# A change to a kernel

A Trainium2 kernel in Tile for eight cores. Each change is traced through the code before it is run; then its result is given, and at the end why.

## The kernel

This version passes the check below. Parts that the changes do not touch are left out, as marked.

~~~python
import ml_dtypes
import numpy as np
import concourse.bass as bass
import concourse.tile as tile
from concourse import mybir
F32 = mybir.dt.float32
BF16 = mybir.dt.bfloat16
ALU = mybir.AluOpType
ACT = mybir.ActivationFunctionType
L = 6
H = 16
T = 256
HB = 34
W = T + HB
NK = T + 33
EPS_LN = 1e-5
INNER = 341
RG = [list(range(8))]
def input_shard_spec():
    return {}
def _tables():
    f = np.arange(32)
# ... lines 23 to 25 left out
    def tab(t, sign):
        t = np.asarray(t, np.float64)
        ang = t[None, :] * inv[:, None]
        s = sc[:, None] ** (sign * (t - 111.0)[None, :] / 16.0)
        r = np.stack([np.cos(ang) * s, -np.sin(ang) * s, np.sin(ang) * s], 1)
        return np.tile(r, (4, 1, 1))
# ... lines 32 to 34 left out
def _masks():
    m = np.zeros((2, 32, 128), np.float32)
    i = np.arange(32)[:, None]
    a = np.arange(64)[None, :]
    m[:, :, 0:64] = np.where((a >= i) & (a <= i + 32), 0.0, -1e30)
    m[0, 0, 64:96] = -1e30
    return np.tile(m, (1, 4, 1))
# ... lines 42 to 45 left out
    def tab(t, sign):
        t = np.asarray(t, np.float64)[:, None]
        s = sc[None, :] ** (sign * (t - 48.0) / 16.0)
        return np.stack([np.cos(t * inv) * s, np.sin(t * inv) * s], 1)
# ... lines 50 to 73 left out
    for cc in range(8):
# ... lines 75 to 88 left out
def kernel(tc, ins, outs):
# ... lines 90 to 93 left out
    with es:
        cp = es.enter_context(tc.tile_pool(name="cp", bufs=1))
        e2 = contextlib.ExitStack()
        wk = e2.enter_context(tc.tile_pool(name="wk", bufs=2))
        wk3 = e2.enter_context(tc.tile_pool(name="wk3", bufs=3))
        ps = e2.enter_context(tc.tile_pool(name="ps", bufs=1, space=bass.MemoryType.PSUM))
        def bankA():
            return ps.tile([128, 512], F32, name="bankA", bufs=2)
        def bankM():
            return ps.tile([128, 512], F32, name="bankM", bufs=2)
        bS = ps.tile([128, 2, 512], F32, name="bS")
        bO = ps.tile([128, 2, 512], F32, name="bO")
        V = nc.vector
        class _Act:
            def __init__(self):
                self.pre = None
                self.seen = []
            def _dep(self, inst, to):
                tc.add_manual_dep(inst.ins, to.ins.name, mybir.DependencyInfo(mybir.DependencyClass.NoSync, mybir.DependencyReason.DATA), reason="function set order")
            def load(self, name):
                p = nc.scalar.preload_act_table_set(name)
                for i in self.seen:
                    self._dep(p, i)
                self.pre, self.seen = p, []
            def _run(self, i, func=None):
                if func in (ACT.Square, ACT.Identity, ACT.Copy):
                    return i
                if self.pre is not None:
                    self._dep(i, self.pre)
                self.seen.append(i)
                return i
            def activation(self, **kw):
                return self._run(nc.scalar.activation(**kw), kw["func"])
            def copy(self, **kw):
                return self._run(nc.scalar.copy(**kw), ACT.Copy)
        S = _Act()
        G = nc.gpsimd
        MM = nc.tensor.matmul
        pid = nc.partition_id()
        half = pid % 2
        slot = (pid // 2) * 2
        x4 = cp.tile([128, 4, 128], BF16, name="x4")
# ... lines 136 to 140 left out
        cbf = cp.tile([128, cn.shape[1]], BF16, name="cbf")
        nc.scalar.dma_start(out=cbf[:], in_=cdram[:, :])
        def C(n):
            o, w = co[n]
            return cbf[:, o:o + w]
        ident = C("ident")
        b32 = C("b32")
        den = C("den")
        ti, te = C("ti"), C("te")
        hmask = C("hmask").rearrange("p (g m) -> p g m", g=8)
        def load(name, shape, ap, eng=None):
            t = cp.tile(shape, BF16, name=name)
            (eng or nc.sync).dma_start(out=t[:], in_=ap)
            return t
        cvec = load("cvec", [128, 1], ins["L0_c"][bass.ds(pid // 2, 1), :].rearrange("o p -> p o"), nc.gpsimd)
        wmod = load("wmod", [128, 768], ins["L0_wmod"][:, :], nc.scalar)
        wa = cp.tile([128, 4, 128], BF16, name="wa")
# ... lines 158 to 160 left out
        rows4 = cp.tile([4, 128], BF16, name="rows4")
        for j, n in enumerate(("bq", "bk", "bv", "bo")):
            nc.sync.dma_start(out=rows4[j:j + 1, :], in_=ins["L0_attn_" + n].rearrange("(o p) -> o p", o=1))
        bvrow = load("bvrow", [1, 128], ins["L0_attn_bv"].rearrange("(o p) -> o p", o=1))
        md = nc.inline_tensor(_masks().astype(ml_dtypes.bfloat16))
        mask = cp.tile([128, 128], BF16, name="mask")
        nc.gpsimd.dma_start(out=mask[:], in_=md[bass.ds(half, 1), :, :].rearrange("o p q -> p (o q)"))
        fl = np.zeros((2, 128, 1), np.float32)
        fl[1] = 1.0
        fd = nc.inline_tensor(fl)
        flag = cp.tile([128, 1], F32, name="flag")
        nc.gpsimd.dma_start(out=flag[:], in_=fd[bass.ds(half, 1), :, :].rearrange("o p q -> p (o q)"))
        r6 = cp.tile([6, 128 * 3 + 682], BF16, name="r6")
        o = 0
        ro = {}
        for n, w in (("ln_g", 128), ("ln_b", 128), ("b2", 128), ("b1", 682)):
            nc.sync.dma_start(out=r6[:, o:o + w], in_=ins["L0_ffn_" + n][:, :])
            ro[n] = o
            o += w
        qs6 = cp.tile([6, 2, 64], BF16, name="qs6")
        for qk, n in enumerate(("q_scale", "k_scale")):
            nc.sync.dma_start(out=qs6[:, qk, :], in_=ins["L0_ffn_" + n][:, :])
        td = nc.inline_tensor(_tables())
        tabf = cp.tile([128, 6 * 256 + 3 * 37], F32, name="tabf")
        wqkv = cp.tile([128, L, 3072], BF16, name="wqkv")
        wo = cp.tile([128, L, 8, 128], BF16, name="wo")
        w1 = cp.tile([128, L, 682], BF16, name="w1")
        w2 = cp.tile([128, L, 3, 128], BF16, name="w2")
        for l in range(L):
            nc.sync.dma_start(out=wqkv[:, l, :], in_=ins["L0_ffn_Wqkv"][l])
            if l == 0:
                nc.sync.dma_start(out=tabf[:], in_=td[:, :])
            nc.sync.dma_start(out=w1[:, l, :], in_=ins["L0_ffn_W1"][l])
            nc.sync.dma_start(out=wo[:, l], in_=ins["L0_ffn_Wo"][l].rearrange("(c r) d -> r c d", r=128))
            nc.sync.dma_start(out=w2[:, l, 0:2, :], in_=ins["L0_ffn_W2"][l, 0:256].rearrange("(c r) d -> r c d", r=128))
            nc.sync.dma_start(out=w2[0:85, l, 2, :], in_=ins["L0_ffn_W2"][l, 256:341])
        tab = tabf[:, 0:1536].rearrange("p (a b) -> p a b", a=6)
        tabh = tabf[:, 1536:].rearrange("p (a b) -> p a b", a=3)
        Vz = [cp.tile([128, 4, 1024], BF16, name="Vz0")]
        epsc = cp.tile([128, 1], F32, name="epsc")
        V.memset(epsc[:], EPS_LN)
        tiny = cp.tile([128, 1], F32, name="tiny")
        V.memset(tiny[:], 2.0 ** -64)
        SET = "natural_log_exp_and_others"
        S.load(SET)
        def modulation(cvec, T_, mps):
            c0 = T_([128, 1], F32, "mc0")
            V.tensor_scalar(out=c0[:], in0=cvec[:], scalar1=-80.0, scalar2=None, op0=ALU.max)
            th = T_([128, 1], F32, "th")
            nc.scalar.activation(out=th[:], in_=c0[:], func=ACT.Exp, scale=-1.0)
            th1 = T_([128, 1], F32, "th1")
            V.tensor_scalar(out=th1[:], in0=th[:], scalar1=1.0, scalar2=None, op0=ALU.add)
            th2 = T_([128, 1], F32, "th2")
            V.reciprocal(out=th2[:], in_=th1[:])
            sc_ = T_([128, 1], BF16, "sc_")
            V.tensor_tensor(out=sc_[:], in0=th2[:], in1=cvec[:], op=ALU.mult)
            for j in range(6):
                MM(mps[:, j:j + 1], lhsT=wmod[:, j * 128:(j + 1) * 128], rhs=sc_[:], start=True, stop=True)
            mod = T_([128, 6], F32, "mod")
            V.tensor_copy(out=mod[:], in_=mps[:, 0:6])
            modp = T_([128, 6], F32, "modp")
            V.tensor_scalar(out=modp[:], in0=mod[:], scalar1=1.0, scalar2=None, op0=ALU.add)
            gsg = T_([128, 6], F32, "gsg")
            V.tensor_scalar(out=gsg[:], in0=mod[:], scalar1=0.0, scalar2=2.0, op0=ALU.is_ge, op1=ALU.mult)
            gab = T_([128, 6], F32, "gab")
            V.scalar_tensor_tensor(out=gab[:], in0=mod[:], scalar=-1.0, in1=mod[:], op0=ALU.mult, op1=ALU.max)
            V.tensor_scalar(out=gab[:], in0=gab[:], scalar1=0.25, scalar2=None, op0=ALU.max)
            gg = T_([128, 6], F32, "gg")
            V.scalar_tensor_tensor(out=gg[:], in0=gsg[:], scalar=-1.0, in1=gab[:], op0=ALU.add, op1=ALU.mult)
            return mod, modp, gg
        mod, modp, gg = modulation(cvec, lambda sh, dt, n: cp.tile(sh, dt, name=n), bankA())
        sa, ca, ga = mod[:, 0:1], modp[:, 1:2], gg[:, 2:3]
        sb, cb, gb = mod[:, 3:4], modp[:, 4:5], gg[:, 5:6]
        hT = cp.tile([128, 512], BF16, name="hT")
        xT = cp.tile([128, W], F32, name="xT")
        ph = bankA()
        px = bankA()
        mv = cp.tile([128, 4, V.BN_AGGR_DIM], F32, name="mv")
        lg = cp.tile([128, 4], F32, name="lg")
        rs = cp.tile([128, 4], F32, name="rs")
        for j in range(4):
            sn = wk.tile([128, V.BN_STATS_DIM], F32, name="sn")
            V.bn_stats(out=sn[:], in_=x4[:, j, :])
            V.bn_aggr(out=mv[:, j, :], in_=sn[:])
        S.activation(out=lg[:], in_=mv[:, :, 1], func=ACT.Ln, bias=epsc[:])
        S.activation(out=rs[:], in_=lg[:], func=ACT.Exp, scale=-0.5)
        for j in range(4):
            xn = wk.tile([128, 128], BF16, name="xn")
            V.tensor_scalar(out=xn[:], in0=x4[:, j, :], scalar1=mv[:, j, 0:1], scalar2=rs[:, j:j + 1], op0=ALU.subtract, op1=ALU.mult)
            MM(ph[:, j * 128:(j + 1) * 128], lhsT=xn[:], rhs=ident, start=True, stop=True)
            MM(px[:, j * 128:(j + 1) * 128], lhsT=x4[:, j, :], rhs=ident, start=True, stop=True)
        S.activation(out=hT[:], in_=ph[:], func=ACT.Identity, scale=ca, bias=sa)
        wps = bankA()
        for j in range(4):
            MM(wps[:, j * 128:(j + 1) * 128], lhsT=wa[:, j, :], rhs=ident, start=True, stop=True)
        wT = cp.tile([128, 4, 128], BF16, name="wT")
        V.tensor_copy(out=wT[:], in_=wps[:].rearrange("p (a b) -> p a b", a=4))
        aps_ = bankM()
        MM(aps_[:, 0:4], lhsT=rows4[:], rhs=ident[0:4, 0:4], start=True, stop=True)
        veca = cp.tile([128, 4], F32, name="veca")
        V.tensor_copy(out=veca[:], in_=aps_[:, 0:4])
        onesr = cp.tile([1, 128], BF16, name="onesr")
        V.memset(onesr[:], 1.0)
        MM(aps_[:, 128:256], lhsT=onesr[:], rhs=bvrow[:], start=True, stop=True)
        bvr = cp.tile([128, 128], F32, name="bvr")
        V.tensor_copy(out=bvr[:], in_=aps_[:, 128:256])
        gbo = cp.tile([128, 1], F32, name="gbo")
        V.tensor_tensor(out=gbo[:], in0=veca[:, 3:4], in1=ga, op=ALU.mult)
        V.tensor_scalar(out=xT[:], in0=px[:, 222:512], scalar1=gbo[:], scalar2=None, op0=ALU.add)
        big = wk.tile([128, 8192], BF16, name="big", bufs=1)
        wbd = big[:, 4096:5120].rearrange("p (a b) -> p a b", a=16)
        bmask = C("bmask")
        V.tensor_tensor(out=wbd, in0=wrf[:].unsqueeze(1).to_broadcast([128, 16, 64]),
                        in1=bmask.unsqueeze(2).to_broadcast([128, 16, 64]), op=ALU.mult)
        wbf = big[:, 4096:5120]
        kps = bankA()
        MM(kps[:], lhsT=wT[:, 1, :], rhs=hT[:], start=True, stop=True)
        kT = cp.tile([128, 512], BF16, name="kT")
        V.tensor_scalar(out=kT[:], in0=kps[:], scalar1=veca[:, 1:2], scalar2=None, op0=ALU.add)
        ksq = cp.tile([128, 512], BF16, name="ksq")
        S.activation(out=ksq[:], in_=kps[:], func=ACT.Square, bias=veca[:, 1:2])
        eps_ = bankM()
        for j in range(4):
            MM(eps_[:, j * 16:(j + 1) * 16], lhsT=ksq[:, j * 128:(j + 1) * 128], rhs=bmask, start=True, stop=True)
        va = cp.tile([128, 4, 144], BF16, name="va")
        S.activation(out=va[:, :, 128:144], in_=eps_[:, 0:64].rearrange("p (a b) -> p a b", a=4), func=ACT.Exp, scale=-0.5)
        vp = bankA()
        for j in range(4):
            MM(vp[:, j * 128:(j + 1) * 128], lhsT=hT[:, j * 128:(j + 1) * 128], rhs=wT[:, 2, :], start=True, stop=True)
        vt = cp.tile([128, 4, 128], BF16, name="vt")
        V.tensor_tensor(out=vt[:], in0=vp[:].rearrange("p (a b) -> p a b", a=4), in1=bvr[:].unsqueeze(1).to_broadcast([128, 4, 128]), op=ALU.add)
        V.tensor_tensor(out=va[:, :, 0:128].rearrange("p a (h d) -> p a h d", h=16), in0=vt[:].rearrange("p a (h d) -> p a h d", h=16),
                        in1=va[:, :, 128:144].unsqueeze(3).to_broadcast([128, 4, 16, 8]), op=ALU.mult)
        alpha = big[:, 0:4096].rearrange("p (a b) -> p a b", a=4)
        for j in range(4):
            for hh in range(2):
                lp = bankM()
                MM(lp[:], lhsT=kT[:, j * 128:(j + 1) * 128], rhs=wbf[:, hh * 512:(hh + 1) * 512], start=True, stop=True)
                S.activation(out=alpha[:, j, hh * 512:(hh + 1) * 512], in_=lp[:], func=ACT.Exp)
        qps = bankA()
        MM(qps[:, 0:W], lhsT=wT[:, 0, :], rhs=hT[:, 222:512], start=True, stop=True)
        qT = cp.tile([128, W], BF16, name="qT")
        V.tensor_scalar(out=qT[:], in0=qps[:, 0:W], scalar1=veca[:, 0:1], scalar2=None, op0=ALU.add)
        vps = bankA()
        col = 0
        place = {}
# ... lines 307 to 310 left out
        CH = [(0, 128), (128, 128), (256, 85)]
# ... lines 312 to 317 left out
        vec = cp.tile([128, col], F32, name="vec")
        b1c = place["b1", 0, 0]
        V.tensor_copy(out=vec[:, 0:b1c], in_=vps[:, 0:b1c])
        lnb16 = cp.tile([128, 6], BF16, name="lnb16")
        V.tensor_copy(out=lnb16[:], in_=vps[:, place["ln_b"]:place["ln_b"] + 6])
        def b1v(t):
            return t[:, b1c:b1c + 36].rearrange("p (a c l) -> p a c l", a=2, c=3)
# ... lines 325 to 327 left out
        qr6 = cp.tile([6, 2, 2, 4, 32], BF16, name="qr6")
# ... lines 329 to 334 left out
        scal = cp.tile([128, L, 2, 2], F32, name="scal")
        V.tensor_copy(out=scal[:], in_=sps[:, 0:24].rearrange("p (k x l) -> p l k x", k=2, x=2))
        def vcol(key, l):
            return vec[:, place[key] + l: place[key] + l + 1]
        D = cp.tile([128, 8], F32, name="D")
        Db = cp.tile([128, 8], BF16, name="Db")
        nbd = big[:, 6144:7168].rearrange("p (a b) -> p a b", a=8)
        dbd = big[:, 7168:8192].rearrange("p (a b) -> p a b", a=8)
        phi = wk.tile([128, 8, W], BF16, name="phi", tag="KR")
# ... lines 344 to 354 left out
        V.tensor_copy(out=Db[:], in_=D[:])
# ... lines 356 to 364 left out
        rza = cp.tile([128, 1], F32, name="rza")
        V.reciprocal(out=rza[:], in_=za[:, 0:1])
        zfs = cp.tile([128, W], F32, name="zfs")
        V.tensor_scalar(out=rza[:], in0=rza[:], scalar1=2.0 ** -24, scalar2=None, op0=ALU.mult)
        V.tensor_scalar(out=zfs[:], in0=zf[:, 0:W], scalar1=1e-6 * 2.0 ** -24, scalar2=None, op0=ALU.mult)
        V.scalar_tensor_tensor(out=zfs[:], in0=dn[:, 0:W], scalar=rza[:], in1=zfs[:], op0=ALU.mult, op1=ALU.add)
        S.activation(out=zfs[:], in_=zfs[:], func=ACT.Ln)
        rdn = cp.tile([128, W], F32, name="rdn")
        S.activation(out=rdn[:], in_=zfs[:], func=ACT.Exp, scale=-1.0)
        ctx = cp.tile([128, W], BF16, name="ctx")
        V.scalar_tensor_tensor(out=ctx[:], in0=nm[:, 0:W], scalar=rza[:], in1=rdn[:], op0=ALU.mult, op1=ALU.mult)
        op_ = bankA()
        MM(op_[:, 0:W], lhsT=wT[:, 3, :], rhs=ctx[:], start=True, stop=True)
        AXX = mybir.AxisListType.X
        def chk_a():
            w2s = cp.tile([128, 64], BF16, name="w2s")
# ... lines 381 to 383 left out
            mxs = cp.tile([128, 3], F32, name="mxs")
            V.memset(mxs[:], 0.0)
            V.tensor_reduce(out=mxs[:, 0:1], in_=va[:, :, 128:144], axis=mybir.AxisListType.XY, op=ALU.min)
            V.tensor_reduce(out=mxs[0:64, 1:2], in_=wn[0:64, 0:16], axis=AXX, op=ALU.max)
            V.tensor_reduce(out=mxs[:, 2:3], in_=zfc[:], axis=AXX, op=ALU.max, apply_absolute_value=True)
            ok = cp.tile([128, 1], F32, name="ok")
            V.tensor_scalar(out=ok[:], in0=mxs[:, 0:1], scalar1=9e-27, scalar2=None, op0=ALU.is_ge)
            V.scalar_tensor_tensor(out=ok[:], in0=mxs[:, 1:2], scalar=53.0, in1=ok[:], op0=ALU.is_le, op1=ALU.mult)
            V.scalar_tensor_tensor(out=ok[:], in0=mxs[:, 2:3], scalar=42.6, in1=ok[:], op0=ALU.is_le, op1=ALU.mult)
            V.scalar_tensor_tensor(out=ok[:], in0=zac[:], scalar=1e9, in1=ok[:], op0=ALU.is_le, op1=ALU.mult)
            V.scalar_tensor_tensor(out=ok[:], in0=zac[:], scalar=1e-9, in1=ok[:], op0=ALU.is_ge, op1=ALU.mult)
            return ok
        zfc = cp.tile([128, W], F32, name="zfc")
        S.activation(out=zfc[:], in_=zf[:, 0:W], func=ACT.Ln, scale=2.0 ** -24)
        zac = cp.tile([128, 1], F32, name="zac")
        V.tensor_copy(out=zac[:], in_=za[:, 0:1])
        x1b = cp.tile([128, W], BF16, name="x1b")
        V.scalar_tensor_tensor(out=x1b[:], in0=op_[:, 0:W], scalar=ga, in1=xT[:], op0=ALU.mult, op1=ALU.add)
        x1 = cp.tile([128, W], F32, name="x1")
        V.scalar_tensor_tensor(out=x1[:], in0=op_[:, 0:W], scalar=ga, in1=xT[:], op0=ALU.mult, op1=ALU.add)
        def lnorm(src, src_bf, n, out_fn):
            cps = bankM()
            MM(cps[:, 0:n], lhsT=C("cen"), rhs=src_bf, start=True, stop=True)
            mp = cps if n <= 256 else bankA()
            MM(mp[:, 512 - n:512], lhsT=C("mean"), rhs=src_bf, start=True, stop=True)
            sq = wk.tile([128, W], BF16, name="sqln")
            S.activation(out=sq[:, 0:n], in_=cps[:, 0:n], func=ACT.Square)
            xc = wk.tile([128, W], F32, name="xc", bufs=1)
            V.tensor_tensor(out=xc[:, 0:n], in0=src, in1=mp[:, 512 - n:512], op=ALU.subtract)
            MM(cps[:, 0:n], lhsT=C("mean"), rhs=sq[:, 0:n], start=True, stop=True)
            S.activation(out=cps[:, 0:n], in_=cps[:, 0:n], func=ACT.Ln, bias=epsc[:])
            rstd = wk.tile([128, W], F32, name="rstd", bufs=1)
            S.activation(out=rstd[:, 0:n], in_=cps[:, 0:n], func=ACT.Exp, scale=-0.5)
            out_fn(xc[:, 0:n], rstd[:, 0:n])
        ysh = cp.tile([128, T + 1], F32, name="ysh")
        ysb = wk.tile([128, W], BF16, name="ysb")
        V.memset(ysh[0:64, T:T + 1], 0.0)
        V.memset(ysb[0:64, W - 1:W], 0.0)
        sbf = cp.tile([128, 1], F32, name="sbf")
        V.tensor_tensor(out=sbf[:], in0=flag[:], in1=sb, op=ALU.mult)
        def fin0(xc, rstd):
            t_ = wk.tile([128, W], F32, name="t_", bufs=1)
            V.scalar_tensor_tensor(out=t_[:], in0=xc, scalar=cb, in1=rstd, op0=ALU.mult, op1=ALU.mult)
            V.tensor_scalar(out=ysb[0:64, 33:W - 1], in0=t_[0:64, HB:W], scalar1=sb[0:64], scalar2=None, op0=ALU.add)
            V.tensor_scalar(out=ysb[64:128, HB:W], in0=t_[64:128, HB:W], scalar1=sb[64:128], scalar2=None, op0=ALU.add)
            V.tensor_scalar(out=t_[:, 0:HB], in0=t_[:, 0:HB], scalar1=flag[:], scalar2=sbf[:], op0=ALU.mult, op1=ALU.add)
            G.tensor_copy(out=ysb[0:64, 0:33], in_=t_[0:64, 1:HB])
            G.tensor_copy(out=ysb[64:128, 0:HB], in_=t_[64:128, 0:HB])
            S.activation(out=ysh[0:64, 0:T], in_=t_[0:64, HB:W], func=ACT.Identity, bias=sb[0:64])
            S.activation(out=ysh[64:128, 1:T + 1], in_=t_[64:128, HB:W], func=ACT.Identity, bias=sb[64:128])
        lnorm(x1[:], x1b[:], W, fin0)
        b1f = cp.tile([128, 36], F32, name="b1f")
        def b1prep(l):
            bp = bankM()
            for part in range(2):
                for ci, (c0, cw) in enumerate(CH):
                    k = part * 3 + ci
                    MM(bp[0:cw, k:k + 1], lhsT=w1[:, l, part * INNER + c0: part * INNER + c0 + cw], rhs=lnb16[:, l:l + 1], start=True, stop=True)
            bo_ = b1f[:, l * 6:l * 6 + 6].rearrange("p (a c) -> p a c", a=2)
            bi_ = bp[:, 0:6].rearrange("p (a c) -> p a c", a=2)
            V.tensor_tensor(out=bo_[:, :, 0:2], in0=bi_[:, :, 0:2], in1=b1v(vec)[:, :, 0:2, l], op=ALU.add)
            V.tensor_tensor(out=bo_[0:85, :, 2], in0=bi_[0:85, :, 2], in1=b1v(vec)[0:85, :, 2, l], op=ALU.add)
        GSET = "gelu_and_others"
        Vz.append(cp.tile([128, 4, 1024], BF16, name="Vz1"))
        st = [dict() for _ in range(L + 1)]
        st[0]["ysb"] = ysb
        x1g = cp.tile([128, T], F32, name="x1g")
        gb2 = cp.tile([128, 1], F32, name="gb2")
        xo = cp.tile([128, T], BF16, name="xo")
        mine = [cp.tile([128, 264], BF16, name="mine0"), cp.tile([128, 128], BF16, name="mine1")]
        every = [None, None]
        def finish(c, fin):
            t0, n = FC[c]
            V.scalar_tensor_tensor(out=xo[:, t0:t0 + n], in0=fin, scalar=gb, in1=x1g[:, t0:t0 + n], op0=ALU.mult, op1=ALU.add)
            tp = bankM()
            m = mine[c]
            if c == 0:
                MM(tp[:, 0:128], lhsT=xo[:, 0:128], rhs=ident, start=True, stop=True)
                MM(tp[0:1, 128:256], lhsT=xo[:, 128:129], rhs=ident, start=True, stop=True)
                V.tensor_copy(out=m[:, 0:128], in_=tp[:, 0:128])
                V.tensor_copy(out=m[0:1, 128:256], in_=tp[0:1, 128:256])
            else:
                MM(tp[0:127, 0:128], lhsT=xo[:, 129:256], rhs=ident, start=True, stop=True)
                V.tensor_copy(out=m[0:127, :], in_=tp[0:127, 0:128])
            w = 264 - 136 * c
            ev = wk.tile([128, 8, w], BF16, name="ev", tag="KR")
            every[c] = ev
            with tc.collective(replica_groups=RG, shared_outs=[ev[:]], sems=1) as cc:
                (recv,) = cc.sems
                inc = cc.remote_dma_broadcast_einops(ev[:], m[:], remote_sem=recv, repeat="R p f -> S p R f")
                cc.wait_inc(recv, inc, acquire=[ev[:]])
            od = out.rearrange("b s d -> (b s) d").rearrange("(r t) d -> t r d", r=8)
            if c == 0:
                nc.sync.dma_start(out=od[0:128], in_=ev[:, :, 0:128])
                nc.scalar.dma_start(out=od[128:129], in_=ev[0:1, :, 128:256])
            else:
                nc.sync.dma_start(out=od[129:256], in_=ev[0:127])
        def prep(l):
            E = V if l == 0 else G
            wp = wk.tile([128, 2, 4, 2, 128], BF16, name="wp")
            tl = wk.tile([128, 2, 4, 256], BF16, name="tl")
            th_ = wk.tile([128, 4, 37], BF16, name="th_")
            for qk in (1, 0):
                for X in range(2):
                    E.tensor_copy(out=wp[:, qk, :, X, :].rearrange("p g (h f) -> p g h f", h=4),
                                  in_=wqkv[:, l, qk * 1024:(qk + 1) * 1024].rearrange("p (g h x f) -> p g h x f", g=4, h=4, x=2)[:, :, :, X, :])
            for qk in (1, 0):
                sX = scal[:, l, qk, :].unsqueeze(2)
                sR = scal[:, l, qk, ::-1].unsqueeze(2)
                G.tensor_tensor(out=tl[:, qk, 0:2, :], in0=tab[:, qk * 3:qk * 3 + 1, :].to_broadcast([128, 2, 256]), in1=sX.to_broadcast([128, 2, 256]), op=ALU.mult)
                G.tensor_tensor(out=tl[:, qk, 2:4, :], in0=tab[:, qk * 3 + 1:qk * 3 + 3, :], in1=sR.to_broadcast([128, 2, 256]), op=ALU.mult)
                h0, hn = (0, 35) if qk else (35, 2)
                G.tensor_tensor(out=th_[:, 0:2, h0:h0 + hn], in0=tabh[:, 0:1, h0:h0 + hn].to_broadcast([128, 2, hn]), in1=sX.to_broadcast([128, 2, hn]), op=ALU.mult)
                G.tensor_tensor(out=th_[:, 2:4, h0:h0 + hn], in0=tabh[:, 1:3, h0:h0 + hn], in1=sR.to_broadcast([128, 2, hn]), op=ALU.mult)
            d = st[l]
            d["wp"], d["tl"], d["th"] = wp, tl, th_
            d["KR"] = wk.tile([128, 4, 2, NK], BF16, name="KR", tag="KR")
            d["QR"] = wk.tile([128, 4, 2, T], BF16, name="QR")
        TC = [(2, 128), (130, 126)]
        FC = [(0, 129), (129, 127)]
        def QK(l, c, gp, qk):
            d = st[l]
            t0, n = TC[c]
            pa = bankA()
            pv = pa[:].rearrange("p (x t) -> p x t", x=2)[:, :, 0:2 * n]
            for gi in range(2):
                for X in range(2):
                    MM(pv[:, X, gi * n:(gi + 1) * n], lhsT=d["wp"][:, qk, gp * 2 + gi, X, :], rhs=d["ysb"][:, 33 + t0:33 + t0 + n], start=True, stop=True)
            raw = wk3.tile([128, 2, 256], BF16, name="raw")
            S.copy(out=raw[:, :, 0:2 * n], in_=pv)
            sq = wk3.tile([128, 2, 256], BF16, name="sq")
            V.tensor_tensor(out=sq[:, :, 0:2 * n], in0=raw[:, :, 0:2 * n], in1=raw[:, :, 0:2 * n], op=ALU.mult)
            nps = bankM()
            nv = nps[:, 0:2 * n]
            for X in range(2):
                MM(nv, lhsT=b32, rhs=sq[:, X, 0:2 * n], start=(X == 0), stop=(X == 1))
            S.activation(out=nv, in_=nv, func=ACT.Ln, scale=2.0 ** 24, bias=tiny[:])
            rr = wk3.tile([128, 256], BF16, name="rr")
            S.activation(out=rr[:, 0:2 * n], in_=nv, func=ACT.Exp, scale=-0.5)
            V.tensor_scalar(out=rr[:, 0:2 * n], in0=rr[:, 0:2 * n], scalar1=1e12 * 2.0 ** -12, scalar2=None, op0=ALU.min)
            p1 = wk3.tile([128, 2, 256], BF16, name="p1")
            p2 = wk3.tile([128, 2, 256], BF16, name="p2")
            def v4(t):
                return t[:, :, 0:2 * n].rearrange("p x (g t) -> p x g t", g=2)
            dst = d["KR"][:, gp * 2:gp * 2 + 2, :, 33 + t0:33 + t0 + n] if qk else d["QR"][:, gp * 2:gp * 2 + 2, :, t0:t0 + n]
            tb = d["tl"][:, qk, :, t0:t0 + n]
            (G if qk else V).tensor_tensor(out=v4(p1), in0=v4(raw), in1=tb[:, 0:2, :].unsqueeze(2).to_broadcast([128, 2, 2, n]), op=ALU.mult)
            V.tensor_tensor(out=v4(p2), in0=v4(raw[:, ::-1, :]), in1=tb[:, 2:4, :].unsqueeze(2).to_broadcast([128, 2, 2, n]), op=ALU.mult)
            V.tensor_tensor(out=p2[:, :, 0:2 * n], in0=p1[:, :, 0:2 * n], in1=p2[:, :, 0:2 * n], op=ALU.add)
            V.tensor_tensor(out=dst.rearrange("p g x t -> p x g t"), in0=v4(p2),
                            in1=rr[:, 0:2 * n].rearrange("p (g t) -> p g t", g=2).unsqueeze(1).to_broadcast([128, 2, 2, n]), op=ALU.mult)
        def VV(l, b, hh, eng):
            pv = bankA()
            for par in range(2):
                k0 = 1 + 32 * (2 * b + par)
                MM(pv[par * 64:par * 64 + 64, :], lhsT=st[l]["ysb"][:, k0:k0 + 64], rhs=wqkv[:, l, 2048 + hh * 512:2048 + (hh + 1) * 512],
                   start=True, stop=True, tile_position=(0, par * 64))
            dst = Vz[l % 2][:, b, hh * 512:(hh + 1) * 512]
            if eng:
                V.tensor_copy(out=dst, in_=pv[:])
            else:
                S.copy(out=dst, in_=pv[:])
        def HL(l):
            d = st[l]
            yb = d["ysb"]
            ph_ = bankA()
            for c in range(8):
                MM(ph_[:, c * 37:c * 37 + 35], lhsT=d["wp"][:, 1, c // 2, c % 2, :], rhs=yb[:, 0:35], start=True, stop=True)
                MM(ph_[:, c * 37 + 35:c * 37 + 37], lhsT=d["wp"][:, 0, c // 2, c % 2, :], rhs=yb[:, 33:35], start=True, stop=True)
            pv = ph_[:, 0:296].rearrange("p (g x t) -> p g x t", g=4, x=2)
            sqh = wk.tile([128, 4, 2, 37], BF16, name="sqh")
# ... lines 555 to 559 left out
            lnh = wk.tile([128, 4, 37], F32, name="lnh")
            S.activation(out=lnh[:], in_=nv, func=ACT.Ln, scale=2.0 ** 24, bias=tiny[:])
            rh = wk.tile([128, 4, 37], BF16, name="rh")
            S.activation(out=rh[:], in_=lnh[:], func=ACT.Exp, scale=-0.5)
            kh = wk.tile([128, 4, 2, 37], BF16, name="kh")
            for X in range(2):
                V.scalar_tensor_tensor(out=kh[:, :, X, :], in0=rh[:], scalar=1e12 * 2.0 ** -12, in1=pv[:, :, X, :], op0=ALU.min, op1=ALU.mult)
            h1 = wk.tile([128, 4, 2, 37], BF16, name="h1")
            h2 = wk.tile([128, 4, 2, 37], BF16, name="h2")
            V.tensor_tensor(out=h1[:], in0=kh[:], in1=d["th"][:, 0:2, :].unsqueeze(1).to_broadcast([128, 4, 2, 37]), op=ALU.mult)
            V.tensor_tensor(out=h2[:], in0=kh[:, :, ::-1, :], in1=d["th"][:, 2:4, :].unsqueeze(1).to_broadcast([128, 4, 2, 37]), op=ALU.mult)
            V.tensor_tensor(out=d["KR"][:, :, :, 0:35], in0=h1[:, :, :, 0:35], in1=h2[:, :, :, 0:35], op=ALU.add)
            V.tensor_tensor(out=d["QR"][:, :, :, 0:2], in0=h1[:, :, :, 35:37], in1=h2[:, :, :, 35:37], op=ALU.add)
        def AS(l, c, gp, pr):
# ... lines 574 to 576 left out
            for par in range(2):
                for e in range(2):
# ... lines 579 to 581 left out
                    if last is not None:
                        tc.add_manual_dep(m_.ins, last.ins.name, mybir.DependencyInfo(mybir.DependencyClass.NoSync, mybir.DependencyReason.DATA), reason="bank flags")
            if c == 0:
                for e in range(2):
                    r = slice((2 * pr + e) * 32, (2 * pr + e) * 32 + 32)
                    MM(bS[0:64, e, h0:h0 + 128], lhsT=mask[r, 64:128], rhs=te[r, :], start=False, stop=False, skip_group_check=True, tile_position=((2 * pr + e) * 32, 0))
            for gi in range(2):
                for j in range(2):
                    for X in range(2):
                        for par in range(2):
                            for e in range(2):
# ... lines 593 to 595 left out
                                o_ = h0 + gi * 64 + j * 32
                                m_ = MM(bS[par * 64:par * 64 + 64, e, o_:o_ + 32], lhsT=d["KR"][r, gp * 2 + gi, X, 1 + t0:65 + t0],
                                        rhs=d["QR"][r, gp * 2 + gi, X, t0:32 + t0], start=False, stop=(X == 1), skip_group_check=True, tile_position=(hp * 32, par * 64))
            st[0]["lastS"] = m_
            pt = wk3.tile([128, 2, 128], BF16, name="pt")
            S.activation(out=pt[:], in_=bS[:, :, h0:h0 + 128], func=ACT.Exp, scale=8.0)
            d["pt", c, gp, pr] = pt
        def AR(l, c, gp, pr):
            d = st[l]
            pt = d["pt", c, gp, pr]
            if gp == 0 and pr == 0:
                d["on", c] = wk.tile([128, 2, 4, 128], BF16, name="on")
            h0 = pr * 256
            for par in range(2):
                for e in range(2):
                    MM(bO[e * 64:e * 64 + 64, par, h0 + 128:h0 + 256], lhsT=den[par * 64:par * 64 + 64, 0:64], rhs=pt[par * 64:par * 64 + 64, e, :],
                       start=True, stop=True, tile_position=(par * 64, e * 64))
            for gi in range(2):
                for j in range(2):
                    for par in range(2):
                        for e in range(2):
                            hd = (gp * 2 + gi) * 4 + pr * 2 + e
                            o_ = gi * 64 + j * 32
                            MM(bO[e * 64:e * 64 + 64, par, h0 + o_:h0 + o_ + 32], lhsT=Vz[l % 2][par * 64:par * 64 + 64, 2 * c + j, hd * 64:hd * 64 + 64],
                               rhs=pt[par * 64:par * 64 + 64, e, o_:o_ + 32], start=True, stop=True, tile_position=(par * 64, e * 64))
            dn_ = bO[:, :, h0 + 128:h0 + 256]
            u = l * 8 + c * 4 + gp * 2 + pr
            for e in range(2):
                m_ = MM(bS[:, e, 128 + 2 * u:130 + 2 * u], lhsT=pt[:, e, :], rhs=C("sel"), start=True, stop=True, skip_group_check=True)
                tc.add_manual_dep(m_.ins, st[0]["lastS"].ins.name, mybir.DependencyInfo(mybir.DependencyClass.NoSync, mybir.DependencyReason.DATA), reason="bank flags")
            st[0]["lastS"] = m_
            S.activation(out=dn_, in_=dn_, func=ACT.Ln)
            rd = wk.tile([128, 2, 128], BF16, name="rd")
            S.activation(out=rd[:], in_=dn_, func=ACT.Exp, scale=-1.0)
            V.tensor_tensor(out=d["on", c][:, pr, gp * 2:gp * 2 + 2, :].rearrange("p g (j r t) -> p r (g j) t", j=2, r=2),
                            in0=bO[:, :, h0:h0 + 128].rearrange("p r (g t) -> p r g t", g=4),
                            in1=rd[:].rearrange("p r (g t) -> p r g t", g=4), op=ALU.mult)
        def FFa(l, c):
# ... lines 634 to 636 left out
            on = d["on", c]
            ap_ = bankM()
            for k in range(8):
                MM(ap_[:, 0:n], lhsT=wo[:, l, k, :], rhs=on[:, k % 2, k // 2, :], start=(k == 0), stop=(k == 7))
# ... lines 641 to 643 left out
            if c == 1:
                mx = wk.tile([128, 16], BF16, name="mx")
                G.memset(mx[:], 0.0)
                G.tensor_copy(out=mx[64:128, 0:1], in_=ysh[64:128, 256:257])
                mr = wk.tile([128, 8, 16], BF16, name="mr")
                with tc.collective(replica_groups=RG, shared_outs=[mr[:]], sems=1) as cc:
                    (recv,) = cc.sems
                    inc = cc.remote_dma_broadcast_einops(mr[:], mx[:], remote_sem=recv, repeat="R p f -> S p R f")
                    cc.wait_inc(recv, inc, acquire=[mr[:]])
                G.tensor_scalar(out=ysh[64:128, 0:1], in0=mr[64:128, bass.ds(slot, 1), 0:1].rearrange("p o f -> p (o f)"), scalar1=flag[64:128], scalar2=None, op0=ALU.mult)
            f0, fn = FC[c]
            y2 = wk.tile([128, 129], BF16, name="y2")
            V.tensor_copy(out=y2[:, 0:fn], in_=ysh[:, f0:f0 + fn])
            if l == L - 1 and c == 0:
                mm = wk.tile([128, 2], F32, name="mm")
                dall = bS[:, :, 128:128 + 16 * L]
                V.tensor_reduce(out=mm[:, 0:1], in_=dall, axis=mybir.AxisListType.XY, op=ALU.max)
                V.tensor_reduce(out=mm[:, 1:2], in_=dall, axis=mybir.AxisListType.XY, op=ALU.min)
                V.scalar_tensor_tensor(out=okA[:], in0=mm[:, 0:1], scalar=2.0 ** 60, in1=okA[:], op0=ALU.is_le, op1=ALU.mult)
                V.scalar_tensor_tensor(out=okA[:], in0=mm[:, 1:2], scalar=2.0 ** -60, in1=okA[:], op0=ALU.is_ge, op1=ALU.mult)
                V.tensor_scalar(out=mine[0][:, 256:257], in0=okA[:], scalar1=-1.0, scalar2=1.0, op0=ALU.mult, op1=ALU.add)
            if l == L - 1:
                tl_ = slice(f0, f0 + fn)
                V.scalar_tensor_tensor(out=x1g[0:64, tl_], in0=ysh[0:64, tl_], scalar=gb[0:64], in1=x1g[0:64, tl_], op0=ALU.mult, op1=ALU.add)
                V.scalar_tensor_tensor(out=x1g[64:128, tl_], in0=ysh[64:128, f0 + 1:f0 + fn + 1], scalar=gb[64:128], in1=x1g[64:128, tl_], op0=ALU.mult, op1=ALU.add)
            xh = wk.tile([128, 129], BF16, name="xhf")
            d["xh", c] = xh
            def fin1(xc, rstd):
                V.scalar_tensor_tensor(out=xh[:, 0:fn], in0=xc, scalar=vcol("ln_g", l), in1=rstd, op0=ALU.mult, op1=ALU.mult)
            lnorm(ysh[:, f0:f0 + fn], y2[:, 0:fn], fn, fin1)
        def FFb(l, c):
            d = st[l]
            t0, n = FC[c]
            xh = d["xh", c]
            S.load(GSET)
            pg = bankA()
            pa = bankA()
            for ci, (c0, cw) in enumerate(CH):
                MM(pg[0:cw, ci * n:(ci + 1) * n], lhsT=w1[:, l, INNER + c0:INNER + c0 + cw], rhs=xh[:, 0:n], start=True, stop=True)
            for ci, (c0, cw) in enumerate(CH):
                MM(pa[0:cw, ci * n:(ci + 1) * n], lhsT=w1[:, l, c0:c0 + cw], rhs=xh[:, 0:n], start=True, stop=True)
            ags = []
            for ci, (c0, cw) in enumerate(CH):
                ge = wk3.tile([128, 129], F32, name="ge")
                S.activation(out=ge[0:cw, 0:n], in_=pg[0:cw, ci * n:(ci + 1) * n], func=ACT.Gelu, bias=b1f[0:cw, l * 6 + 3 + ci:l * 6 + 4 + ci])
                ag = wk3.tile([128, 129], BF16, name="ag")
                V.scalar_tensor_tensor(out=ag[0:cw, 0:n], in0=pa[0:cw, ci * n:(ci + 1) * n], scalar=b1f[0:cw, l * 6 + ci:l * 6 + 1 + ci], in1=ge[0:cw, 0:n], op0=ALU.add, op1=ALU.mult)
                ags.append(ag)
            fin = bankM()[:, 0:n]
            for ci, (c0, cw) in enumerate(CH):
                MM(fin, lhsT=w2[0:cw, l, ci, :], rhs=ags[ci][0:cw, 0:n], start=(ci == 0), stop=(ci == 2))
            if l < L - 1 or c == 1:
                S.load(SET)
            if l == L - 1:
                finish(c, fin)
                return
            b2c = vcol("b2", l)
            V.scalar_tensor_tensor(out=ysh[64:128, t0 + 1:t0 + n + 1], in0=fin[64:128, :], scalar=b2c[64:128], in1=ysh[64:128, t0 + 1:t0 + n + 1], op0=ALU.add, op1=ALU.add)
            V.scalar_tensor_tensor(out=ysh[0:64, t0:t0 + n], in0=fin[0:64, :], scalar=b2c[0:64], in1=ysh[0:64, t0:t0 + n], op0=ALU.add, op1=ALU.add)
            if c == 1:
                st[l + 1]["ysb"] = wk.tile([128, W], BF16, name="ysb")
            yb = st[l + 1]["ysb"]
            if c == 0:
                V.tensor_copy(out=yb[:, 34:163], in_=ysh[:, 1:130])
                G.tensor_copy(out=yb[0:64, 33:34], in_=ysh[0:64, 0:1])
            else:
                V.tensor_copy(out=yb[:, 163:290], in_=ysh[:, 130:257])
                hr = wk.tile([128, 8, 34], BF16, name="hr")
                d["hr"] = hr
                with tc.collective(replica_groups=RG, shared_outs=[hr[:]], sems=1) as cc:
                    (recv,) = cc.sems
                    inc = cc.remote_dma_broadcast_einops(hr[:], yb[:, 256:290], remote_sem=recv, repeat="R p f -> S p R f")
                    cc.wait_inc(recv, inc, acquire=[hr[:]])
                hsl = hr[:, bass.ds(slot, 1), :].rearrange("p o f -> p (o f)")
                G.tensor_scalar(out=yb[:, 0:33], in0=hsl[:, 0:33], scalar1=flag[:], scalar2=None, op0=ALU.mult)
                G.tensor_scalar(out=yb[64:128, 33:34], in0=hsl[64:128, 33:34], scalar1=flag[64:128], scalar2=None, op0=ALU.mult)
        prep(0)
        V.tensor_tensor(out=gb2[:], in0=gb, in1=vcol("b2", L - 1), op=ALU.mult)
        G.tensor_scalar(out=x1g[:], in0=x1[:, HB:W], scalar1=gb2[:], scalar2=None, op0=ALU.add)
        G.memset(mine[0][:], 0.0)
        G.memset(mine[1][:], 0.0)
        for qk in (1, 0):
            QK(0, 1, 0, qk)
        QK(0, 1, 1, 1)
        QK(0, 1, 1, 0)
        VV(0, 3, 0, 0)
        VV(0, 3, 1, 1)
        for l in range(L):
            nx = l + 1 < L
            QK(l, 0, 0, 1)
            QK(l, 0, 0, 0)
            VV(l, 2, 0, 0)
            VV(l, 2, 1, 0)
# ... lines 737 to 760 left out
            if l == 0:
                okA = chk_a()
            if nx:
                prep(l + 1)
# ... lines 765 to 769 left out
                QK(l + 1, 1, 0, 1)
            FFa(l, 0)
            if nx:
                QK(l + 1, 1, 0, 0)
                QK(l + 1, 1, 1, 1)
            FFb(l, 0)
            if nx:
                QK(l + 1, 1, 1, 0)
            if nx:
                VV(l + 1, 3, 0, 0)
                VV(l + 1, 3, 1, 1)
        bps = bankM()
        MM(bps[0:1, 0:8], lhsT=C("den")[:, 0:1], rhs=every[0][:, :, 256], start=True, stop=True)
        nbad = cp.tile([1, 1], mybir.dt.int32, name="nbad")
        with nc.allow_low_precision("a count"):
            V.tensor_reduce(out=nbad[:], in_=bps[0:1, 0:8], axis=AXX, op=ALU.add)
        rv = nc.values_load(nbad[0:1, 0:1], min_val=0, max_val=1024)
        def fallback():
            fp = fs.enter_context(tc.tile_pool(name="fp", bufs=1))
            pf = fs.enter_context(tc.tile_pool(name="pf", bufs=1, space=bass.MemoryType.PSUM))
            A = nc.scalar
            XY = mybir.AxisListType.XY
            cnt = [0]
            def P():
                return pf.tile([128, 512], F32, name="fA", bufs=4)
            def P2():
                return pf.tile([128, 2, 512], F32, name="fB", bufs=2)
            def F(shape, dt=F32, name=None):
                cnt[0] += 1
                return fp.tile(shape, dt, name=name or "f%d" % cnt[0])
            def bc(ap, d, shape):
                return ap.unsqueeze(d).to_broadcast(shape)
# ... lines 802 to 807 left out
            mkd = nc.inline_tensor(mks)
            nc.sync.dma_start(out=ropo[:], in_=tqd[:, :, :])
            nc.sync.dma_start(out=ropp[:], in_=tkd[:, :, :])
            nc.sync.dma_start(out=mkt[:], in_=mkd[:, :, :])
            wbd = F([128, 16, 64], BF16)
            bmask = C("bmask")
# ... lines 814 to 873 left out
            with tc.For_i(0, 4, 1) as b:
# ... lines 875 to 994 left out
                def fin0_(xc, r):
                    V.scalar_tensor_tensor(out=xc[:], in0=xc[:], scalar=fcb, in1=r[:], op0=ALU.mult, op1=ALU.mult)
                    V.tensor_scalar(out=yf[0:64, 0:512], in0=xc[0:64], scalar1=fsb[0:64], scalar2=None, op0=ALU.add)
                    V.tensor_scalar(out=yf[64:128, 1:513], in0=xc[64:128], scalar1=fsb[64:128], scalar2=None, op0=ALU.add)
                    V.tensor_copy(out=yb[:, 32:545], in_=yf[:])
                ln_fm(x1f[:], x1h[:], fin0_)
                with tc.For_i(0, L, 1) as l:
# ... lines 1002 to 1012 left out
                    with tc.For_i(0, 4, 1) as i:
# ... lines 1014 to 1017 left out
                        def proj(cols, n, w0):
                            t = P2()
                            for hh in range(2):
                                MM(t[0:n, hh, :], lhsT=yi[:, cols], rhs=wl[:, w0 + hh * 512:w0 + (hh + 1) * 512], start=True, stop=True)
                            return t
# ... lines 1023 to 1035 left out
                        for c in range(8):
# ... lines 1037 to 1048 left out
                            V.tensor_tensor(out=sm[:], in0=sp[:, :, 0:160], in1=bc(mk[:], 1, [128, 2, 160]), op=ALU.add)
                            V.tensor_reduce(out=mx_[:], in_=sm[:], axis=AXX, op=ALU.max)
                            V.tensor_tensor(out=sm[:], in0=sm[:], in1=bc(mx_[:], 2, [128, 2, 160]), op=ALU.subtract)
                            A.activation(out=sm[:], in_=sm[:], func=ACT.Exp, scale=8.0)
                            V.tensor_reduce(out=mx_[:], in_=sm[:], axis=AXX, op=ALU.add)
                            V.reciprocal(out=mx_[:], in_=mx_[:])
                            pb = F([128, 2, 160], BF16, "fpb")
# ... lines 1056 to 1071 left out
                        for c in range(8):
                            MM(t[:, 0:128], lhsT=wol[:, c, :], rhs=onf[:, c, :], start=(c == 0), stop=(c == 7))
                        V.tensor_tensor(out=yf[0:64, bass.ds(i * 128, 128)], in0=t[0:64, 0:128], in1=yf[0:64, bass.ds(i * 128, 128)], op=ALU.add)
                        V.tensor_tensor(out=yf[64:128, bass.ds(i * 128 + 1, 128)], in0=t[64:128, 0:128], in1=yf[64:128, bass.ds(i * 128 + 1, 128)], op=ALU.add)
                    V.tensor_copy(out=x1h[:], in_=yf[:, 0:512])
                    xhf_ = F([128, 512], BF16, "fxh")
                    def finf(xc, r):
                        V.scalar_tensor_tensor(out=xhf_[:], in0=xc[:], scalar=lv[:, 0:1], in1=r[:], op0=ALU.mult, op1=ALU.mult)
# ... lines 1080 to 1093 left out
                    V.scalar_tensor_tensor(out=yf[0:64, 0:512], in0=t[0:64, :], scalar=lv[0:64, 1:2], in1=yf[0:64, 0:512], op0=ALU.add, op1=ALU.add)
                    V.scalar_tensor_tensor(out=yf[64:128, 1:513], in0=t[64:128, :], scalar=lv[64:128, 1:2], in1=yf[64:128, 1:513], op0=ALU.add, op1=ALU.add)
                    V.tensor_copy(out=yb[:, 32:545], in_=yf[:])
                xof = F([128, 512], BF16, "fxo")
                V.scalar_tensor_tensor(out=xof[0:64], in0=yf[0:64, 0:512], scalar=fgb[0:64], in1=x1f[0:64], op0=ALU.mult, op1=ALU.add)
                V.scalar_tensor_tensor(out=xof[64:128], in0=yf[64:128, 1:513], scalar=fgb[64:128], in1=x1f[64:128], op0=ALU.mult, op1=ALU.add)
                t = P()
                for j in range(4):
                    MM(t[:, j * 128:(j + 1) * 128], lhsT=xof[:, j * 128:(j + 1) * 128], rhs=ident, start=True, stop=True)
                ot = F([128, 4, 128], BF16, "fot")
                V.tensor_copy(out=ot[:], in_=t[:].rearrange("p (j d) -> p j d", j=4))
                nc.sync.dma_start(out=out[bass.ds(b, 1), :, :].rearrange("o (j p) d -> p (o j) d", p=128), in_=ot[:])
        e2.close()
        with tc.If(rv > 0, preferred_fallthrough_block=False):
            with contextlib.ExitStack() as fs:
                fallback()
~~~

## The check

Each version is built for the chip and then run in the instruction-level simulator with its race detector on. The run must end, and the outputs must be finite and agree with the reference within bounds. A version can fail by a data race, a semaphore race, a deadlock, NaN or inf, wrong values, a read of memory that it has not written, or a refusal by the build. The simulator fills memory that was never written with NaN and refuses most reads of bytes that still belong to an earlier tile. Tile gives a tile its slot at its first write; tiles of one tag take their slots in the order in which the code first writes them, while other ready work may be reordered; a deadlock over slots is found when the kernel is built.

## Change 1, to the kernel above

~~~diff
--- before.py
+++ after.py
@@ -228,9 +228,6 @@
             gg = T_([128, 6], F32, "gg")
             V.scalar_tensor_tensor(out=gg[:], in0=gsg[:], scalar=-1.0, in1=gab[:], op0=ALU.add, op1=ALU.mult)
             return mod, modp, gg
-        mod, modp, gg = modulation(cvec, lambda sh, dt, n: cp.tile(sh, dt, name=n), bankA())
-        sa, ca, ga = mod[:, 0:1], modp[:, 1:2], gg[:, 2:3]
-        sb, cb, gb = mod[:, 3:4], modp[:, 4:5], gg[:, 5:6]
         hT = cp.tile([128, 512], BF16, name="hT")
         xT = cp.tile([128, W], F32, name="xT")
         ph = bankA()
@@ -249,6 +246,9 @@
             V.tensor_scalar(out=xn[:], in0=x4[:, j, :], scalar1=mv[:, j, 0:1], scalar2=rs[:, j:j + 1], op0=ALU.subtract, op1=ALU.mult)
             MM(ph[:, j * 128:(j + 1) * 128], lhsT=xn[:], rhs=ident, start=True, stop=True)
             MM(px[:, j * 128:(j + 1) * 128], lhsT=x4[:, j, :], rhs=ident, start=True, stop=True)
+        mod, modp, gg = modulation(cvec, lambda sh, dt, n: cp.tile(sh, dt, name=n), bankA())
+        sa, ca, ga = mod[:, 0:1], modp[:, 1:2], gg[:, 2:3]
+        sb, cb, gb = mod[:, 3:4], modp[:, 4:5], gg[:, 5:6]
         S.activation(out=hT[:], in_=ph[:], func=ACT.Identity, scale=ca, bias=sa)
         wps = bankA()
         for j in range(4):
@@ -450,7 +450,7 @@
         x1g = cp.tile([128, T], F32, name="x1g")
         gb2 = cp.tile([128, 1], F32, name="gb2")
         xo = cp.tile([128, T], BF16, name="xo")
-        mine = [cp.tile([128, 264], BF16, name="mine0"), cp.tile([128, 128], BF16, name="mine1")]
+        mine = [cp.tile([128, 256], BF16, name="mine0"), cp.tile([128, 128], BF16, name="mine1")]
         every = [None, None]
         def finish(c, fin):
             t0, n = FC[c]
@@ -465,18 +465,18 @@
             else:
                 MM(tp[0:127, 0:128], lhsT=xo[:, 129:256], rhs=ident, start=True, stop=True)
                 V.tensor_copy(out=m[0:127, :], in_=tp[0:127, 0:128])
-            w = 264 - 136 * c
-            ev = wk.tile([128, 8, w], BF16, name="ev", tag="KR")
+            w = 256 - 128 * c
+            if c == 1:
+                ev = wk.tile([128, 8, w], BF16, name="ev", tag="KR")[:]
+            else:
+                ev = Vz[L % 2][:].rearrange("p a (b d) -> p (a b) d", d=256)[:, 0:8, :]
             every[c] = ev
-            with tc.collective(replica_groups=RG, shared_outs=[ev[:]], sems=1) as cc:
+            with tc.collective(replica_groups=RG, shared_outs=[ev], sems=1) as cc:
                 (recv,) = cc.sems
-                inc = cc.remote_dma_broadcast_einops(ev[:], m[:], remote_sem=recv, repeat="R p f -> S p R f")
-                cc.wait_inc(recv, inc, acquire=[ev[:]])
+                inc = cc.remote_dma_broadcast_einops(ev, m[:], remote_sem=recv, repeat="R p f -> S p R f")
+                cc.wait_inc(recv, inc, acquire=[ev])
             od = out.rearrange("b s d -> (b s) d").rearrange("(r t) d -> t r d", r=8)
-            if c == 0:
-                nc.sync.dma_start(out=od[0:128], in_=ev[:, :, 0:128])
-                nc.scalar.dma_start(out=od[128:129], in_=ev[0:1, :, 128:256])
-            else:
+            if c == 1:
                 nc.sync.dma_start(out=od[129:256], in_=ev[0:127])
         def prep(l):
             E = V if l == 0 else G
@@ -654,14 +654,6 @@
             f0, fn = FC[c]
             y2 = wk.tile([128, 129], BF16, name="y2")
             V.tensor_copy(out=y2[:, 0:fn], in_=ysh[:, f0:f0 + fn])
-            if l == L - 1 and c == 0:
-                mm = wk.tile([128, 2], F32, name="mm")
-                dall = bS[:, :, 128:128 + 16 * L]
-                V.tensor_reduce(out=mm[:, 0:1], in_=dall, axis=mybir.AxisListType.XY, op=ALU.max)
-                V.tensor_reduce(out=mm[:, 1:2], in_=dall, axis=mybir.AxisListType.XY, op=ALU.min)
-                V.scalar_tensor_tensor(out=okA[:], in0=mm[:, 0:1], scalar=2.0 ** 60, in1=okA[:], op0=ALU.is_le, op1=ALU.mult)
-                V.scalar_tensor_tensor(out=okA[:], in0=mm[:, 1:2], scalar=2.0 ** -60, in1=okA[:], op0=ALU.is_ge, op1=ALU.mult)
-                V.tensor_scalar(out=mine[0][:, 256:257], in0=okA[:], scalar1=-1.0, scalar2=1.0, op0=ALU.mult, op1=ALU.add)
             if l == L - 1:
                 tl_ = slice(f0, f0 + fn)
                 V.scalar_tensor_tensor(out=x1g[0:64, tl_], in0=ysh[0:64, tl_], scalar=gb[0:64], in1=x1g[0:64, tl_], op0=ALU.mult, op1=ALU.add)
@@ -671,6 +663,20 @@
             def fin1(xc, rstd):
                 V.scalar_tensor_tensor(out=xh[:, 0:fn], in0=xc, scalar=vcol("ln_g", l), in1=rstd, op0=ALU.mult, op1=ALU.mult)
             lnorm(ysh[:, f0:f0 + fn], y2[:, 0:fn], fn, fin1)
+            if l == L - 1:
+                mm = wk.tile([128, 2], F32, name="mm")
+                d0, d1 = (0, 16 * L - 8) if c == 1 else (16 * L - 16, 16 * L)
+                dall = bS[:, :, 128 + d0:128 + d1]
+                V.tensor_reduce(out=mm[:, 0:1], in_=dall, axis=mybir.AxisListType.XY, op=ALU.max)
+                V.tensor_reduce(out=mm[:, 1:2], in_=dall, axis=mybir.AxisListType.XY, op=ALU.min)
+                V.scalar_tensor_tensor(out=okA[:], in0=mm[:, 0:1], scalar=2.0 ** 60, in1=okA[:], op0=ALU.is_le, op1=ALU.mult)
+                V.scalar_tensor_tensor(out=okA[:], in0=mm[:, 1:2], scalar=2.0 ** -60, in1=okA[:], op0=ALU.is_ge, op1=ALU.mult)
+                if c == 0:
+                    V.tensor_scalar(out=fmine[:, 0:1], in0=okA[:], scalar1=-1.0, scalar2=1.0, op0=ALU.mult, op1=ALU.add)
+                    with tc.collective(replica_groups=RG, shared_outs=[fall[:]], sems=1) as cc:
+                        (recv,) = cc.sems
+                        inc = cc.remote_dma_broadcast_einops(fall[:], fmine[:], remote_sem=recv, repeat="R p f -> S p R f")
+                        cc.wait_inc(recv, inc, acquire=[fall[:]])
         def FFb(l, c):
             d = st[l]
             t0, n = FC[c]
@@ -721,6 +727,9 @@
         V.tensor_tensor(out=gb2[:], in0=gb, in1=vcol("b2", L - 1), op=ALU.mult)
         G.tensor_scalar(out=x1g[:], in0=x1[:, HB:W], scalar1=gb2[:], scalar2=None, op0=ALU.add)
         G.memset(mine[0][:], 0.0)
+        fmine = cp.tile([128, 16], BF16, name="fmine")
+        fall = cp.tile([128, 8, 16], BF16, name="fall")
+        G.memset(fmine[:], 0.0)
         G.memset(mine[1][:], 0.0)
         for qk in (1, 0):
             QK(0, 1, 0, qk)
@@ -779,7 +788,7 @@
                 VV(l + 1, 3, 0, 0)
                 VV(l + 1, 3, 1, 1)
         bps = bankM()
-        MM(bps[0:1, 0:8], lhsT=C("den")[:, 0:1], rhs=every[0][:, :, 256], start=True, stop=True)
+        MM(bps[0:1, 0:8], lhsT=C("den")[:, 0:1], rhs=fall[:, :, 0], start=True, stop=True)
         nbad = cp.tile([1, 1], mybir.dt.int32, name="nbad")
         with nc.allow_low_precision("a count"):
             V.tensor_reduce(out=nbad[:], in_=bps[0:1, 0:8], axis=AXX, op=ALU.add)
@@ -1103,7 +1112,14 @@
                 ot = F([128, 4, 128], BF16, "fot")
                 V.tensor_copy(out=ot[:], in_=t[:].rearrange("p (j d) -> p j d", j=4))
                 nc.sync.dma_start(out=out[bass.ds(b, 1), :, :].rearrange("o (j p) d -> p (o j) d", p=128), in_=ot[:])
+                o4 = ot[:].rearrange("p (a x) d -> p a x d", x=2)
+                ev = every[0]
+                V.tensor_copy(out=ev[:, bass.ds(b * 2, 2), 0:128], in_=o4[:, :, 0, :])
+                V.tensor_copy(out=ev[0:1, bass.ds(b * 2, 2), 128:256], in_=o4[0:1, :, 1, :])
         e2.close()
         with tc.If(rv > 0, preferred_fallthrough_block=False):
             with contextlib.ExitStack() as fs:
                 fallback()
+        od = out.rearrange("b s d -> (b s) d").rearrange("(r t) d -> t r d", r=8)
+        nc.sync.dma_start(out=od[0:128], in_=every[0][:, :, 0:128])
+        nc.scalar.dma_start(out=od[128:129], in_=every[0][0:1, :, 128:256])
~~~

### Trace

1. The diff, hunk by hunk.
   - Setup: `modulation(..., bankA())` and its six views `sa` to `gb` move from before `ph = bankA()` to after the loop that fills `ph` and `px`. PSUM tag `bankA`, `bufs=2`.
   - `mine[0]` shrinks from 264 to 256 columns.
   - `finish`: for c = 0 `ev` becomes a view of `Vz[L % 2]`, while c = 1 keeps tag `KR`. The two output DMAs for c = 0 leave this place.
   - `FFa`: the `bS` range check moves after `lnorm`, is split over c = 1 and c = 0, and for c = 0 broadcasts `fmine` into `fall`.
   - Before the layers: `fmine` [128, 16] and `fall` [128, 8, 16] are new in `cp`, and `fmine` gets a memset.
   - The count matmul reads `fall[:, :, 0]`.
   - Fallback: two copies from `ot` into `every[0]` per trip of `b`.
   - End: the c = 0 output DMAs are issued after the `If`.

2. The moved modulation, slots first. `def bankA(): return ps.tile([128, 512], F32, name="bankA", bufs=2)` makes one tag with two slots. One tile is 512 × 4 = 2048 bytes, one PSUM bank. The pool holds bankA 2 + bankM 2 + bS 2 + bO 2 = 8 banks, which is every PSUM bank a partition has, so no spare bank exists.

   In the old order the first writes of the tag are:
   - `mps`, by the six matmuls;
   - `ph`, by the first matmul of the j loop;
   - `px`, by the second matmul of the j loop.

   `mps` takes slot 0 and `ph` slot 1. `px` waits for the release of `mps`, whose only reader is `V.tensor_copy(out=mod[:], in_=mps[:, 0:6])`. That copy needs `wmod`, `cvec` and the Exp chain, and nothing from `ph` or `px`. The old order proceeds.

3. The new order of first writes is `ph`, `px`, `mps`, then `wps`. At j = 0, `MM(ph[:, 0:128], ...)` takes slot 0 and `MM(px[:, 0:128], ...)` takes slot 1. Trips j = 1, 2 and 3 write the same two tiles. Their inputs are `x4`, `xn`, `mv`, `rs` and `ident`, none of which depends on `mod`, so both tiles are filled. The next first write is `MM(mps[:, j:j + 1], ...)` with j = 0, which needs a third slot, so one of the two must be released.

4. Question: can `ph` be released before `mps` is written? The only printed reader of `ph` is `S.activation(out=hT[:], in_=ph[:], func=ACT.Identity, scale=ca, bias=sa)`. There `ca = modp[:, 1:2]` and `sa = mod[:, 0:1]`. `modp` is computed from `mod`, and `mod` is copied from `mps[:, 0:6]`. So the release of `ph` needs `hT`, `hT` needs `mod`, `mod` needs the matmuls into `mps`, and those matmuls need a slot. Through `ph` the chain is a cycle.

5. Question: can `px` be released instead? Its reader is `V.tensor_scalar(out=xT[:], in0=px[:, 222:512], scalar1=gbo[:], ...)`. `gbo` comes from `V.tensor_tensor(out=gbo[:], in0=veca[:, 3:4], in1=ga, op=ALU.mult)`, and `ga = gg[:, 2:3]` is computed from `gsg` and `gab`, both from `mod`. This release also needs `mps`. Both slots are held by tiles whose last reader waits for the third tile.

6. Question: could reordering break the cycle by writing `mps` before `px`? Other ready work may move, but the tiles of one tag are first written in the code's order, and `px` comes before `mps` at j = 0. The `bankA()` call is now evaluated at the new place as well, and a slot is assigned at first write in any case. No omitted line lies between `ph = bankA()` and the `hT` activation. The cycle therefore stands on every schedule, at setup, before any layer.

7. The `ev` view of `Vz`. `Vz[L % 2]` is `Vz[0]`, a [128, 4, 1024] tile. Splitting d = 256 gives 4 × 4 = 16 blocks, and 0:8 takes 2048 of its 4096 columns. The source has w = 256 columns, so the shapes agree. The last layer, l = 5, reads `Vz[1]`; the last local use of `Vz[0]` is at l = 4. It lies in `cp`, so it outlives `e2.close()`. The view is in bounds.

8. The range check. In `AR` the column offset is 2u with u = 8l + 4c + 2gp + pr. For l = 5, c = 0 gives offsets 80 to 87 and c = 1 gives 88 to 95. The new c = 1 check reads offsets 0 to 87, which includes the c = 0 part of layer 5; the c = 0 check reads 80 to 95. Whether the c = 0 `AR` calls precede `FFa(5, 1)` depends on omitted lines of the layer loop. This stays open and is met far later than step 6.

9. The flag buffers. `G.memset(fmine[:], 0.0)` fills all 16 columns before the loop, and VectorE then writes column 0. `fall` is filled by the broadcast and `wait_inc(..., acquire=[fall[:]])` precedes the count matmul. The names are bound before the first call of `FFa`. Nothing wrong shows here.

10. The fallback copies. In `out`, batch b has 512 rows, as j = 0..3 blocks of 128; rank r = 2b + j // 2 holds 256 rows. `o4[:, a, x, :]` maps j to (a, x), so x = 0 gives rows 0 to 127 of rank 2b + a, and partition 0 of x = 1 gives row 128. That matches `od[0:128]` and `od[128:129]`. The final DMAs run after the `If` on both paths, and where the fallback ran they rewrite equal values.

11. Weighing. The cycle of steps 3 to 6 is certain and needs no data: `mps` wants a third bank of a two-bank tag while the readers of both held banks wait on `mod`. It sits in setup and is expected to be reported when the kernel is built. The doubt in step 8 could matter only in a kernel that gets past it. The forecast is a deadlock over PSUM slots.

Verdict before the run: it deadlocks (chance of passing: 2 in 100).

### Result

The version deadlocked.

~~~text
concourse.bass_interp.DeadlockException: Deadlock detected!
Tile mx_3025 (needed by I-3026, InstMemset from kernel.py::646) is waiting for a slot of tag 'mx' (without tag= or offset=, a tile's tag is its name) of pool 'wk' (bufs=2); all of that tag's slots are held by mx_1171, mx_2106.
Tile bankA_233 (needed by I-244, InstMatmult from kernel.py::218) is waiting for a slot of tag 'bankA' (without tag= or offset=, a tile's tag is its name) of pool 'ps' (bufs=2); all of that tag's slots are held by bankA_198, bankA_199.
Tile wp_2260 (needed by I-2263, InstTensorCopy from kernel.py::488) is waiting for a slot of tag 'wp' (without tag= or offset=, a tile's tag is its name) of pool 'wk' (bufs=2); all of that tag's slots are held by wp_1341, wp_547.
If the tiles on a line above must be live at the same time, raise bufs= for their tag or give some of them another tag.
Core 0, ins I-245, InstMatmult from kernel.py::218 deadlocked waiting for instruction I-244, InstMatmult from kernel.py::218 to start in instruction I-245
Core 0, ins I-246, InstMatmult from kernel.py::218 deadlocked waiting for instruction I-244, InstMatmult from kernel.py::218 to start in instruction I-246
Core 0, ins I-248, InstMatmult from kernel.py::218 deadlocked waiting for instruction I-246, InstMatmult from kernels/tile_own_e
~~~

## Trying a fix

Steps 3 to 6 found this: the message's bankA_233, needed by I-244, is mps; bankA_198 and bankA_199 are ph and px. A repair must give mps a slot outside that tag; bankM's first later claimant, aps_, still finds its second slot.

~~~diff
--- before.py
+++ after.py
@@ -247,5 +247,5 @@
             MM(ph[:, j * 128:(j + 1) * 128], lhsT=xn[:], rhs=ident, start=True, stop=True)
             MM(px[:, j * 128:(j + 1) * 128], lhsT=x4[:, j, :], rhs=ident, start=True, stop=True)
-        mod, modp, gg = modulation(cvec, lambda sh, dt, n: cp.tile(sh, dt, name=n), bankA())
+        mod, modp, gg = modulation(cvec, lambda sh, dt, n: cp.tile(sh, dt, name=n), bankM())
         sa, ca, ga = mod[:, 0:1], modp[:, 1:2], gg[:, 2:3]
         sb, cb, gb = mod[:, 3:4], modp[:, 4:5], gg[:, 5:6]
~~~

The matmuls into mps take an empty bankM slot, so mod, modp and gg appear, hT releases ph, and px follows through aps_, veca and gbo. PSUM stays at eight banks, and eps_ can reuse the slot of mps. The main risk is step 8's open point: the c = 1 check reads offsets 80 to 87, which the c = 0 calls of AR may not have written yet. SBUF grows by only 256 bytes per partition. Chance of passing: 72 in 100.

The patched version read memory that it had not written, or went out of bounds.

~~~text
concourse.bass_interp.WorkerFailure: Worker process crashed during simulation: 1 (exit code 1), 2 (exit code 1), 3 (exit code 1), 4 (exit code 1), 5 (exit code 1), 6 (exit code 1), 7 (exit code 1), 8 (exit code 1)
Worker 1 raised RuntimeError: Attempt to read data for psum tensor bS_106 (id: 1) accessed memory that's partially uninitialized
(The other workers' errors are in this exception's `raised`, and on stderr.)
~~~

### A second try, on top of the first

The first fault is gone: the kernel now builds and runs, and the read that step 8 left open shows. The message names bS_106, partially uninitialized. In AR, unit u = l * 8 + c * 4 + gp * 2 + pr writes offsets 2u and 2u + 1 past column 128. At l = 5, c = 0 covers u = 40 to 43, offsets 80 to 87, and c = 1 covers 88 to 95. The changed bound 16 * L - 8 is 88, so the c = 1 check also reads 80 to 87. FFb makes the next ysb at c = 1 and fills it further at c = 0, so c = 1 goes first, and the c = 0 units of AR likely follow its FFa. The early check must end at 16 * L - 16 = 80, after layer 4; the c = 0 check already covers 80 to 95, so nothing escapes.

~~~diff
--- before.py
+++ after.py
@@ -666,5 +666,5 @@
             if l == L - 1:
                 mm = wk.tile([128, 2], F32, name="mm")
-                d0, d1 = (0, 16 * L - 8) if c == 1 else (16 * L - 16, 16 * L)
+                d0, d1 = (0, 16 * L - 16) if c == 1 else (16 * L - 16, 16 * L)
                 dall = bS[:, :, 128 + d0:128 + d1]
                 V.tensor_reduce(out=mm[:, 0:1], in_=dall, axis=mybir.AxisListType.XY, op=ALU.max)
~~~

Offsets 0 to 79 come from layers 0 to 4, all written before the last layer, and the c = 0 check reads 80 to 95 at the place where the passing kernel read the whole range, so both reads meet written columns and together cover all 96. The remaining risk lies in parts not yet reached: the broadcast into Vz[0], the new flag collective and the output stores after the If. Each looked sound in the trace, which outweighs the doubt. Chance of passing: 83 in 100.

The patched version passed the check.

The first try's run no longer reported the deadlock. "A repair must give mps a slot outside that tag" is too strict: leaving the `modulation` call before `ph`, as in the kernel that passed, also avoids the cycle. The last run passed with the bound 80; it was not run on a chip. The patch cures both faults for the check. `eps_` may wait for the slot of `mps`, but the moved modulation and the split range check stay, covering all 96 columns. That the c = 0 units of `AR` follow `FFa(5, 1)` was inferred: the lines of the layer loop that call `AR` are left out. "at the place where the passing kernel read the whole range" is not exact: the c = 0 check now follows `lnorm` in the same `FFa` call.

## Why change 1 failed

The deadlock is decided by a rule from the printed check: tiles of one tag are first written in code order, and a deadlock over their slots is found when the kernel is built. Before the change `modulation` was called ahead of `ph`, so `mps` came first and its release needed neither `ph` nor `px`.

The second fault was hidden behind the first. Memory must be written before it is read, and the simulator refuses a read of PSUM that was never written. Before the change one check in `FFa(5, 0)` read all 96 columns of the range in both banks of `bS`, after every unit of `AR` had filled its columns. A check placed earlier may cover only the units finished by then.

On a chip. The build stops while the instructions are being ordered, so no program exists and nothing reaches a chip.

The trace in hindsight. Steps 3 to 6 decide the deadlock, and they hold. Step 8 left open whether the c = 1 check reads columns not yet written. The first try's run, which got past the deadlock, answered it with a read of partially uninitialized `bS`, and the patched version, which ends that range at `16 * L - 16`, that is 80, passed. Step 8 therefore pointed at a real second fault, not a mere doubt. Steps 7, 9 and 10 are consistent with the pass, since the patches leave those lines alone.

To carry over. When a block that takes a tile from a shared tag is moved below other first writes of that tag, count the tiles still held there and check whether their last readers need the moved block's result. When a check over a buffer is moved earlier or split, recount which parts have been written by then.
